# A change to a kernel

A Trainium2 kernel in raw Bass. Each change is traced through the code before it is run; then its result is given, and at the end why.

## The inputs

From the reference program:

~~~python
kernel_name = 'mk_flamingo_gated_d1_seqx_r8_8cf8cb'
~~~

The reference program's inputs, by name, type and shape:

~~~text
x: float32 [32, 64, 512]
ctx_1024: float32 [32, 64, 128]
g_xattn: float32 [1]
g_ffn: float32 [1]
L0_xattn_Wq: float32 [64, 64]
L0_xattn_Wk: float32 [64, 64]
L0_xattn_Wv: float32 [64, 64]
L0_xattn_Wskip: float32 [64, 64]
L0_ffn_kernel: bool [512, 512]
L0_ffn_scale: float32 []
~~~

## The kernel

This version passes the check below.

~~~python
from contextlib import ExitStack
import concourse.bass as bass
from concourse import mybir
F32 = mybir.dt.float32
F16 = mybir.dt.float16
U8 = mybir.dt.uint8
ALU = mybir.AluOpType
ACT = mybir.ActivationFunctionType
AX_X = mybir.AxisListType.X
P = 128
EPS = 1e-5
def live(count):
    return not isinstance(count, int) or count > 0
def flamingo_gated_block(nc, x, ctx, g_xattn, g_ffn, Wq, Wk, Wv, Wskip, signs, scale, out):
    B, C, N = x.shape
    M = ctx.shape[2]
    PAIRS = B * C // P
    NT = N // P
    WARM_UP = 7
    assert 2 * C == P and M == P and N == 4 * P and PAIRS % 2 == 0 and PAIRS >= 8
    x_pairs = x.rearrange("(t b) c n -> (b c) t n", b=2)
    ctx_pairs = ctx.rearrange("(t b) c m -> (b c) t m", b=2)
    out_pairs = out.rearrange("(t b) c n -> (b c) t n", b=2)
    halves = [slice(0, C), slice(C, 2 * C)]
    with ExitStack() as stack:
        def sbuf(name, shape, dtype=F32):
            return stack.enter_context(nc.sbuf_tensor(name, shape, dtype))
        def bank(name, shape):
            return stack.enter_context(nc.psum_tensor(name, shape, F32))
        def sem(name):
            return stack.enter_context(nc.semaphore(name))
        ident = sbuf("ident", [P, P])
        minus_half = sbuf("minus_half", [P, 2])
        wq_sb = sbuf("wq_sb", [C, C])
        wk_sb = sbuf("wk_sb", [C, C])
        wskip_twice = sbuf("wskip_twice", [C, 2, C])
        wv_twice = sbuf("wv_twice", [C, 2, C])
        gates = sbuf("gates", [P, 4])
        tanh_gates = sbuf("tanh_gates", [P, 2])
        ffn_gain = sbuf("ffn_gain", [P, 1])
        signs_raw = sbuf("signs_raw", [P, NT, N], U8)
        signs_sb = sbuf("signs_sb", [P, NT, N], F16)
        score_w = sbuf("score_w", [P, P])
        skip_w = sbuf("skip_w", [P, P])
        value_w = sbuf("value_w", [P, P])
        x_all = sbuf("x_all", [P, PAIRS, N])
        ctx_in = sbuf("ctx_in", [P, 2, M])
        keys_values = sbuf("keys_values", [P, 2, 2, P])
        up = sbuf("up", [P, 2, N])
        x1 = sbuf("x1", [P, 2, N])
        minus_max = sbuf("minus_max", [P, 2, NT])
        sums = sbuf("sums", [P, 2, NT])
        inv_sums = sbuf("inv_sums", [P, 2, NT])
        probs = sbuf("probs", [P, 2, 2, NT, M])
        probs_t = sbuf("probs_t", [P, 2, 2, N])
        moments = sbuf("moments", [P, 2, 6])
        mean_var = sbuf("mean_var", [P, 2, 2])
        var_eps = sbuf("var_eps", [P, 2])
        minus_mean = sbuf("minus_mean", [P, 2])
        rstd = sbuf("rstd", [P, 2])
        shift = sbuf("shift", [P, 2])
        x1_normed = sbuf("x1_normed", [P, NT, P])
        turned_hi = sbuf("turned_hi", [P, NT, P], F16)
        turned_lo = sbuf("turned_lo", [P, NT, P], F16)
        ps_scores = [bank(f"ps_scores{b}", [P, NT, M]) for b in range(2)]
        ps_probs_t = [bank(f"ps_probs_t{b}", [P, N]) for b in range(2)]
        ps_attn = bank("ps_attn", [P, N])
        ps_turned = bank("ps_turned", [P, NT, P])
        ps_ffn = bank("ps_ffn", [P, N])
        ps_kv = bank("ps_kv", [P, 4, P])
        setup_banks = [b[:, 0, :] for b in (ps_scores[0], ps_turned)] + [ps_probs_t[1][:, 0:C]]
        score_w_loaded = sem("score_w_loaded")
        w_loaded = sem("w_loaded")
        gates_loaded = sem("gates_loaded")
        signs_loaded = sem("signs_loaded")
        x_loaded = [sem(f"x_loaded{k}") for k in range(2)]
        ctx_loaded = [sem(f"ctx_loaded{k}") for k in range(2)]
        stored = sem("stored")
        consts_set = sem("consts_set")
        ident_ready = sem("ident_ready")
        tanh_ready = sem("tanh_ready")
        gain_ready = sem("gain_ready")
        w_products = sem("w_products")
        w_ready = sem("w_ready")
        first_keys_made = sem("first_keys_made")
        first_keys_ready = sem("first_keys_ready")
        signs_ready = sem("signs_ready")
        kv_made = sem("kv_made")
        attn_made = sem("attn_made")
        ffn_made = sem("ffn_made")
        x1_turned = sem("x1_turned")
        kv_ready = sem("kv_ready")
        up_ready = sem("up_ready")
        hi_ready = sem("hi_ready")
        probs_t0_ready = sem("probs_t0_ready")
        probs_t1_ready = sem("probs_t1_ready")
        lo_ready = sem("lo_ready")
        x_measured = sem("x_measured")
        x1_ready = sem("x1_ready")
        x1_measured = sem("x1_measured")
        out_ready = sem("out_ready")
        x1_normed_ready = sem("x1_normed_ready")
        scores_made = sem("scores_made")
        max_ready = sem("max_ready")
        exp_ready = sem("exp_ready")
        inv_ready = sem("inv_ready")
        probs_ready = sem("probs_ready")
        probs_turned = sem("probs_turned")
        aggregated = sem("aggregated")
        stats_ready = sem("stats_ready")
        rstd_made = sem("rstd_made")
        norm_ready = sem("norm_ready")
        moments_seen = sem("moments_seen")
        norm_seen = sem("norm_seen")
        block = stack.enter_context(nc.Block())
        def norms_in(t):
            if isinstance(t, int):
                return slice(0 if t + 2 < PAIRS else 1, 2 if t >= 1 else 1)
            return slice(0, 2)
        @block.sync
        def _(sp):
            def load_x(t, par):
                if live(t - 1):
                    sp.wait_ge(x_measured, t - 1)
                sp.dma_start(x_all[:, t, :], x_pairs[:, t, :]).then_inc(x_loaded[par], 16)
            def load_ctx(t, par):
                if live(t - 1):
                    sp.wait_ge(kv_made, t - 1)
                sp.dma_start(ctx_in[:, par, :], ctx_pairs[:, t, :]).then_inc(ctx_loaded[par], 16)
            def load(t, par):
                load_x(t, par)
                load_ctx(t, par)
            def store(t):
                sp.wait_ge(out_ready, t + 1)
                sp.dma_start(out_pairs[:, t, :], x_all[:, t, :]).then_inc(stored, 16)
            load_x(0, 0)
            sp.dma_start(wk_sb[:, :], Wk).then_inc(score_w_loaded, 16)
            sp.dma_start(wq_sb[:, :], Wq).then_inc(score_w_loaded, 16)
            load_ctx(0, 0)
            load_x(1, 1)
            twice = [C, 2, C]
            sp.dma_start(wv_twice[:, :, :], Wv[:, None, :].broadcast_to(twice)).then_inc(w_loaded, 16)
            sp.dma_start(wskip_twice[:, :, :], Wskip[:, None, :].broadcast_to(twice)).then_inc(w_loaded, 16)
            load_ctx(1, 1)
            sp.dma_start(signs_raw[:, :, :], signs.rearrange("(k p) f -> p k f", p=P)).then_inc(signs_loaded, 16)
            LAG = 7
            for t in range(2, LAG):
                load(t, t % 2)
            with sp.Fori(LAG, PAIRS - 2, 2) as t:
                for odd in range(2):
                    load(t + odd, (LAG + odd) % 2)
                    store(t + odd - LAG)
            for t in range(PAIRS - 1, PAIRS):
                load(t, t % 2)
            for t in range(PAIRS - 1 - LAG, PAIRS):
                store(t)
            sp.wait_ge(stored, 16 * PAIRS)
        @block.tensor
        def _(pe):
            def kv(t, par):
                pe.wait_ge(ctx_loaded[par], 16 * (t // 2 + 1) if isinstance(t, int) else (t - par) * 8 + 16)
                if live(t):
                    pe.wait_ge(kv_ready, t)
                pe.matmul(ps_kv[:, 0, :], score_w[:, :], ctx_in[:, par, :], start=True, stop=True)
                pe.matmul(ps_kv[:, 1, :], ctx_in[:, par, :], value_w[:, :], start=True, stop=True).then_inc(kv_made, 1)
            def first_keys():
                pe.wait_ge(ctx_loaded[0], 16)
                pe.wait_ge(w_ready, 1)
                pe.matmul(ps_kv[:, 0, :], score_w[:, :], ctx_in[:, 0, :], start=True, stop=True).then_inc(first_keys_made, 1)
            def first_values():
                pe.wait_ge(w_ready, 3)
                pe.matmul(ps_kv[:, 1, :], ctx_in[:, 0, :], value_w[:, :], start=True, stop=True).then_inc(kv_made, 1)
            def keep_warm(count):
                for _ in range(count):
                    pe.matmul(ps_ffn[:, 0:P], ident[:, :], ident[:, :], start=True, stop=True)
            def scores(t, b, par):
                if b == 0:
                    pe.wait_ge(up_ready, t + 1)
                    if live(t):
                        pe.wait_ge(kv_ready, t + 1)
                    else:
                        pe.wait_ge(first_keys_ready, 1)
                if live(2 * t + b - 1):
                    pe.wait_ge(exp_ready, 2 * t + b - 1)
                half = halves[b]
                for j in range(NT):
                    mm = pe.matmul(ps_scores[b][:, j, :], up[half, par, j * P:(j + 1) * P],
                                   keys_values[half, par, 0, :], start=True, stop=True)
                mm.then_inc(scores_made, 1)
            def values(t, par):
                pe.wait_ge(probs_t0_ready, t + 1)
                pe.wait_ge(probs_t1_ready, t + 1)
                for b, half in enumerate(halves):
                    mm = pe.matmul(ps_attn[half, :], keys_values[:, par, 1, half], probs_t[:, par, b, :],
                                   start=False, stop=True, skip_group_check=True)
                mm.then_inc(attn_made, 1)
            def ffn(t):
                pe.wait_ge(hi_ready, t + 1)
                pe.wait_ge(lo_ready, t + 1)
                if live(t):
                    pe.wait_ge(out_ready, t)
                for part in (turned_hi, turned_lo):
                    for k in range(NT):
                        mm = pe.matmul(ps_ffn[:, :], part[:, k, :], signs_sb[:, k, :],
                                       start=part is turned_hi and k == 0, stop=part is turned_lo and k == NT - 1)
                mm.then_inc(ffn_made, 1)
            def skip(t, par):
                if live(t):
                    pe.wait_ge(x1_ready, t)
                pe.matmul(ps_attn[:, :], skip_w[:, :], up[:, par, :], start=True, stop=False, skip_group_check=True)
            def turn_probs(t, b, par):
                pe.wait_ge(probs_ready, 2 * t + b + 1)
                for j in range(NT):
                    mm = pe.transpose(ps_probs_t[b][:, j * P:(j + 1) * P], probs[:, par, b, j, :], ident[:, :])
                mm.then_inc(probs_turned, 1)
            def turn_x1(t):
                pe.wait_ge(x1_normed_ready, t + 1)
                for k in range(NT):
                    mm = pe.transpose(ps_turned[:, k, :], x1_normed[:, k, :], ident[:, :])
                mm.then_inc(x1_turned, 1)
            def step(t, par, peeled=True):
                now = not peeled or 0 <= t < PAIRS
                before = not peeled or 1 <= t <= PAIRS
                if now:
                    scores(t, 0, par)
                if before:
                    turn_probs(t - 1, 1, 1 - par)
                if now:
                    scores(t, 1, par)
                if not peeled or t >= 3:
                    ffn(t - 3)
                if before:
                    values(t - 1, 1 - par)
                if not peeled or 2 <= t <= PAIRS + 1:
                    turn_x1(t - 2)
                if not peeled or t + 1 < PAIRS:
                    kv(t + 1, 1 - par)
                if now:
                    turn_probs(t, 0, par)
                    skip(t, par)
            pe.wait_ge(ident_ready, 2)
            keep_warm(WARM_UP)
            pe.wait_ge(score_w_loaded, 32)
            for b, half in enumerate(halves):
                mm = pe.matmul(setup_banks[0][half, half], wk_sb[:, :], wq_sb[:, :], start=True, stop=True)
            mm.then_inc(w_products, 1)
            keep_warm(2)
            first_keys()
            scores(0, 0, 0)
            pe.wait_ge(w_loaded, 32)
            for k, w in ((1, wv_twice), (2, wskip_twice)):
                pe.transpose(setup_banks[k][:, 0:C], w[:, :, :].rearrange("o b c -> o (b c)"),
                             ident[0:C, 0:C]).then_inc(w_products, 1)
            scores(0, 1, 0)
            first_values()
            skip(0, 0)
            kv(1, 1)
            keep_warm(4)
            scores(1, 0, 1)
            turn_probs(0, 0, 0)
            scores(1, 1, 1)
            turn_probs(0, 1, 0)
            kv(2, 0)
            values(0, 0)
            turn_probs(1, 0, 1)
            skip(1, 1)
            step(2, 0)
            pe.wait_ge(signs_ready, 1)
            for t in range(3, 5):
                step(t, t % 2)
            with pe.Fori(5, PAIRS - 2, 2) as t:
                for odd in range(2):
                    step(t + odd, (1 + odd) % 2, peeled=False)
            for t in range(PAIRS - 1, PAIRS + 3):
                step(t, t % 2)
        @block.scalar
        def _(act):
            def head(t):
                act.wait_ge(x1_turned, t + 1)
                if live(t):
                    act.wait_ge(ffn_made, t)
                nc.scalar.activation(turned_hi[:, :, :], ps_turned[:, :, :], ACT.Copy).then_inc(hi_ready, 1)
            def exponentials(t, b, par):
                act.wait_ge(max_ready, 2 * t + b + 1)
                for j in range(NT):
                    last = nc.scalar.activation(probs[:, par, b, j, :], ps_scores[b][:, j, :], ACT.Exp,
                                                bias=minus_max[:, b, j:j + 1], accum_out=sums[:, b, j:j + 1])
                last.then_inc(exp_ready, 1)
            def copy_kv(t, par):
                act.wait_ge(kv_made, t + 1)
                if live(t - 1):
                    act.wait_ge(attn_made, t - 1)
                nc.scalar.activation(keys_values[:, par, :, :], ps_kv[:, 0:2, :], ACT.Copy).then_inc(kv_ready, 1)
            def normalize(t, par):
                act.wait_ge(norm_ready, t + 1)
                nc.scalar.activation(up[:, par, :], x_all[:, t, :], ACT.Identity, bias=shift[:, 0:1],
                                     scale=rstd[:, 0:1]).then_inc(up_ready, 1)
            def copy_probs(t, par):
                act.wait_ge(probs_turned, 2 * t + 1)
                if live(t - 1):
                    act.wait_ge(attn_made, t - 1)
                nc.scalar.activation(probs_t[:, par, 0, :], ps_probs_t[0][:, :], ACT.Copy).then_inc(probs_t0_ready, 1)
            def step(t, par, peeled=True):
                now = not peeled or 0 <= t < PAIRS
                if now:
                    exponentials(t, 0, par)
                    exponentials(t, 1, par)
                if not peeled or t + 1 < PAIRS:
                    normalize(t + 1, 1 - par)
                    copy_kv(t + 1, 1 - par)
                if not peeled or 2 <= t <= PAIRS + 1:
                    head(t - 2)
                if now:
                    copy_probs(t, par)
            normalize(0, 0)
            act.wait_ge(first_keys_made, 1)
            nc.scalar.activation(keys_values[:, 0, 0, :], ps_kv[:, 0, :], ACT.Copy).then_inc(first_keys_ready, 1)
            act.wait_ge(gates_loaded, 48)
            nc.scalar.activation(tanh_gates[:, :], gates[:, 0:2], ACT.Tanh).then_inc(tanh_ready, 1)
            normalize(1, 1)
            exponentials(0, 0, 0)
            act.wait_ge(kv_made, 1)
            nc.scalar.activation(keys_values[:, 0, 1, :], ps_kv[:, 1, :], ACT.Copy).then_inc(kv_ready, 1)
            copy_kv(1, 1)
            exponentials(0, 1, 0)
            normalize(2, 0)
            copy_probs(0, 0)
            exponentials(1, 0, 1)
            exponentials(1, 1, 1)
            copy_kv(2, 0)
            copy_probs(1, 1)
            step(2, 0)
            with act.Fori(3, PAIRS - 2, 2) as t:
                for odd in range(2):
                    step(t + odd, (1 + odd) % 2, peeled=False)
            for t in range(PAIRS - 1, PAIRS + 2):
                step(t, t % 2)
        @block.vector
        def _(dve):
            def rest(t):
                dve.wait_ge(hi_ready, t + 1)
                nc.vector.tensor_tensor(turned_lo[:, :, :], ps_turned[:, :, :], turned_hi[:, :, :],
                                        ALU.subtract).then_inc(lo_ready, 1)
            def maxima(t, b):
                dve.wait_ge(scores_made, 2 * t + b + 1)
                nc.vector.tensor_reduce(minus_max[:, b, :], ps_scores[b][:, :, :], AX_X, ALU.max,
                                        negate=True).then_inc(max_ready, 1)
            def measure_x(t, par):
                dve.wait_ge(x_loaded[par], 16 * (t // 2 + 1) if isinstance(t, int) else (t - par) * 8 + 16)
                nc.vector.bn_stats(moments[:, 0, :], x_all[:, t, :]).then_inc(x_measured, 1)
            def residual(t, par):
                if live(t - 1):
                    dve.wait_ge(out_ready, t - 1)
                dve.wait_ge(attn_made, t + 1)
                nc.vector.tensor_tensor(x1[:, par, :], ps_attn[:, :], x_all[:, t, :], ALU.add).then_inc(x1_ready, 1)
            def measure_x1(t, par):
                dve.wait_ge(x1_ready, t + 1)
                nc.vector.bn_stats(moments[:, 1, :], x1[:, par, :]).then_inc(x1_measured, 1)
            def statistics(t):
                cols = norms_in(t)
                if cols.start == 0:
                    dve.wait_ge(x_measured, t + 3)
                if cols.stop == 2:
                    dve.wait_ge(x1_measured, t)
                if live(t + 2):
                    dve.wait_ge(norm_ready, t + 2)
                dve.sem_inc(moments_seen, 1)
                if cols.start == 0:
                    last = nc.vector.bn_aggr(mean_var[:, 0, :], moments[:, 0, :])
                if cols.stop == 2:
                    last = nc.vector.bn_aggr(mean_var[:, 1, :], moments[:, 1, :])
                last.then_inc(aggregated, 1)
                dve.wait_ge(aggregated, t + 3)
                nc.vector.tensor_scalar(minus_mean[:, cols], mean_var[:, cols, 0], -1.0, None, ALU.mult)
                nc.vector.tensor_scalar(var_eps[:, cols], mean_var[:, cols, 1], EPS, None,
                                        ALU.add).then_inc(stats_ready, 1)
            def invert(t, b):
                if live(2 * t + b - 1):
                    dve.wait_ge(probs_ready, 2 * t + b - 1)
                dve.wait_ge(exp_ready, 2 * t + b + 1)
                nc.vector.reciprocal(inv_sums[:, b, :], sums[:, b, :]).then_inc(inv_ready, 1)
            def result(t, par):
                dve.wait_ge(ffn_made, t + 1)
                nc.vector.scalar_tensor_tensor(out=x_all[:, t, :], in0=ps_ffn[:, :], scalar=ffn_gain[:, 0:1],
                                               in1=x1[:, par, :], op0=ALU.mult, op1=ALU.add).then_inc(out_ready, 1)
            def copy_probs(t, par):
                dve.wait_ge(probs_turned, 2 * t + 2)
                if live(t - 1):
                    dve.wait_ge(attn_made, t - 1)
                nc.vector.tensor_copy(probs_t[:, par, 1, :], ps_probs_t[1][:, :]).then_inc(probs_t1_ready, 1)
            def step(t, par, peeled=True):
                now = not peeled or 0 <= t < PAIRS
                before = not peeled or 1 <= t <= PAIRS
                if now:
                    maxima(t, 0)
                if before:
                    copy_probs(t - 1, 1 - par)
                if now:
                    maxima(t, 1)
                    invert(t, 0)
                if not peeled or t + 2 < PAIRS:
                    measure_x(t + 2, par)
                if not peeled or t >= 3:
                    result(t - 3, 1 - par)
                if before:
                    residual(t - 1, 1 - par)
                if now:
                    invert(t, 1)
                if before:
                    measure_x1(t - 1, 1 - par)
                if not peeled or 2 <= t <= PAIRS + 1:
                    rest(t - 2)
                if not peeled or t <= PAIRS:
                    statistics(t)
            def block_diagonal(w, k):
                dve.wait_ge(w_products, k + 1)
                for half in halves:
                    last = nc.vector.tensor_scalar(w[half, half], setup_banks[k][half, half if k == 0 else slice(0, C)],
                                                   tanh_gates[half, 0:1] if k else float(C) ** -0.5, None, ALU.mult)
                last.then_inc(w_ready, 1)
            nc.vector.memset(minus_half[:, :], -0.5).then_inc(consts_set, 1)
            for w in (score_w, skip_w, value_w):
                nc.vector.memset(w[:, :], 0.0).then_inc(consts_set, 1)
            step(-2, 0)
            dve.wait_ge(consts_set, 4)
            block_diagonal(score_w, 0)
            step(-1, 1)
            dve.wait_ge(tanh_ready, 1)
            nc.vector.tensor_tensor(ffn_gain[:, :], tanh_gates[:, 1:2], gates[:, 2:3], ALU.mult).then_inc(gain_ready, 1)
            maxima(0, 0)
            block_diagonal(value_w, 1)
            block_diagonal(skip_w, 2)
            dve.wait_ge(gain_ready, 1)
            maxima(0, 1)
            measure_x(2, 0)
            statistics(0)
            invert(0, 0)
            invert(0, 1)
            maxima(1, 0)
            maxima(1, 1)
            copy_probs(0, 0)
            invert(1, 0)
            measure_x(3, 1)
            residual(0, 0)
            invert(1, 1)
            measure_x1(0, 0)
            statistics(1)
            step(2, 0)
            with dve.Fori(3, PAIRS - 4, 2) as t:
                for odd in range(2):
                    step(t + odd, (1 + odd) % 2, peeled=False)
            for t in range(PAIRS - 3, PAIRS + 3):
                step(t, t % 2)
        @block.gpsimd
        def _(pool):
            def norm_factors(t):
                cols = norms_in(t)
                pool.wait_ge(stats_ready, t + 3)
                if live(t + 2) and (not isinstance(t, int) or t + 1 < PAIRS):
                    pool.wait_ge(up_ready, t + 2)
                nc.gpsimd.tensor_tensor(rstd[:, cols], var_eps[:, cols], minus_half[:, cols],
                                        ALU.pow).then_inc(rstd_made, 1)
                pool.wait_ge(rstd_made, t + 3)
                nc.gpsimd.tensor_tensor(shift[:, cols], minus_mean[:, cols], rstd[:, cols],
                                        ALU.mult).then_inc(norm_ready, 1)
            def normalize_x1(t, par):
                pool.wait_ge(norm_ready, t + 4)
                if live(t):
                    pool.wait_ge(x1_turned, t)
                pool.sem_inc(norm_seen, 1)
                nc.gpsimd.tensor_scalar(x1_normed[:, :, :].rearrange("p k n -> p (k n)"), x1[:, par, :],
                                        rstd[:, 1:2], shift[:, 1:2], ALU.mult, ALU.add).then_inc(x1_normed_ready, 1)
            def divide(t, b, par):
                pool.wait_ge(inv_ready, 2 * t + b + 1)
                nc.gpsimd.tensor_tensor(probs[:, par, b, :, :], probs[:, par, b, :, :],
                                        inv_sums[:, b, :, None].broadcast_to([P, NT, M]),
                                        ALU.mult).then_inc(probs_ready, 1)
            def step(t, par, peeled=True):
                if not peeled or 0 <= t < PAIRS:
                    divide(t, 0, par)
                    divide(t, 1, par)
                if not peeled or t <= PAIRS:
                    norm_factors(t)
                if not peeled or 1 <= t <= PAIRS:
                    normalize_x1(t - 1, 1 - par)
            nc.gpsimd.memset(ident[:, :], 0.0).then_inc(ident_ready, 1)
            pool.wait_ge(ident_ready, 1)
            nc.gpsimd.affine_select(out=ident[:, :], in_=ident[:, :], compare_op=ALU.not_equal, fill=1.0, base=0,
                                    pattern=[[-1, P]], channel_multiplier=1).then_inc(ident_ready, 1)
            for k, scalar in enumerate((g_xattn, g_ffn, scale)):
                pool.dma_start(gates[:, k:k + 1], scalar[None, :].broadcast_to([P, 1])).then_inc(gates_loaded, 16)
            pool.wait_ge(consts_set, 1)
            step(-2, 0)
            step(-1, 1)
            pool.wait_ge(signs_loaded, 16)
            for k in range(NT):
                last = nc.gpsimd.tensor_scalar(signs_sb[:, k, :], signs_raw[:, k, :], 2.0, -1.0, ALU.mult, ALU.add)
            last.then_inc(signs_ready, 1)
            norm_factors(0)
            divide(0, 0, 0)
            divide(0, 1, 0)
            step(1, 1)
            step(2, 0)
            with pool.Fori(3, PAIRS - 4, 2) as t:
                for odd in range(2):
                    step(t + odd, (1 + odd) % 2, peeled=False)
            for t in range(PAIRS - 3, PAIRS + 2):
                step(t, t % 2)
_INS = ["x", "ctx_1024", "g_xattn", "g_ffn", "L0_xattn_Wq", "L0_xattn_Wk", "L0_xattn_Wv", "L0_xattn_Wskip",
        "L0_ffn_kernel", "L0_ffn_scale"]
def kernel(**inputs):
    import numpy as np
    import concourse.bacc as bacc
    from concourse.bass_utils import run_bass_kernel_spmd as run
    nc = bacc.Bacc("TRN2", target_bir_lowering=False, num_devices=1)
    arrays, args = {}, []
    for name in _INS:
        a = np.ascontiguousarray(inputs[name])
        arrays[f"in_{name}"] = a
        args.append(nc.dram_tensor(f"in_{name}", a.shape, mybir.dt.from_np(a.dtype), kind="ExternalInput").ap())
    shape = inputs["x"].shape
    args.append(nc.dram_tensor("out", shape, F32, kind="ExternalOutput").ap())
    flamingo_gated_block(nc, *args)
    return run(nc, [arrays], core_ids=[0]).results[0]["out"]
~~~

## The check

Each version is built for the chip and then run in the instruction-level simulator with its race detector on. The run must end, and the outputs must be finite and agree with the reference within bounds. A version can fail by a data race, a semaphore race, a deadlock, NaN or inf, wrong values, a read of memory that it has not written, or a refusal by the build. The simulator fills memory that was never written with NaN and refuses most reads of bytes that still belong to an earlier tile.

## Change 1, to the kernel above

~~~diff
--- before.py
+++ after.py
@@ -16,6 +16,7 @@
     M = ctx.shape[2]
     PAIRS = B * C // P
     NT = N // P
+    LAST = PAIRS - 1
     WARM_UP = 7
     assert 2 * C == P and M == P and N == 4 * P and PAIRS % 2 == 0 and PAIRS >= 8
     x_pairs = x.rearrange("(t b) c n -> (b c) t n", b=2)
@@ -68,6 +69,7 @@
         ps_turned = bank("ps_turned", [P, NT, P])
         ps_ffn = bank("ps_ffn", [P, N])
         ps_kv = bank("ps_kv", [P, 4, P])
+        ps_last_ffn = ps_scores[0][:, :, :].rearrange("p k m -> p (k m)")
         setup_banks = [b[:, 0, :] for b in (ps_scores[0], ps_turned)] + [ps_probs_t[1][:, 0:C]]
         score_w_loaded = sem("score_w_loaded")
         w_loaded = sem("w_loaded")
@@ -87,6 +89,7 @@
         signs_ready = sem("signs_ready")
         kv_made = sem("kv_made")
         attn_made = sem("attn_made")
+        head_used = sem("head_used")
         ffn_made = sem("ffn_made")
         x1_turned = sem("x1_turned")
         kv_ready = sem("kv_ready")
@@ -194,16 +197,18 @@
                     mm = pe.matmul(ps_attn[half, :], keys_values[:, par, 1, half], probs_t[:, par, b, :],
                                    start=False, stop=True, skip_group_check=True)
                 mm.then_inc(attn_made, 1)
+            def ffn_part(t, part, sums_to, made):
+                turned, ready = ((turned_hi, hi_ready), (turned_lo, lo_ready))[part]
+                pe.wait_ge(ready, t + 1)
+                for k in range(NT):
+                    mm = pe.matmul(sums_to[:, :], turned[:, k, :], signs_sb[:, k, :],
+                                   start=part == 0 and k == 0, stop=part == 1 and k == NT - 1)
+                mm.then_inc(made, 1)
             def ffn(t):
-                pe.wait_ge(hi_ready, t + 1)
-                pe.wait_ge(lo_ready, t + 1)
                 if live(t):
                     pe.wait_ge(out_ready, t)
-                for part in (turned_hi, turned_lo):
-                    for k in range(NT):
-                        mm = pe.matmul(ps_ffn[:, :], part[:, k, :], signs_sb[:, k, :],
-                                       start=part is turned_hi and k == 0, stop=part is turned_lo and k == NT - 1)
-                mm.then_inc(ffn_made, 1)
+                ffn_part(t, 0, ps_ffn, head_used)
+                ffn_part(t, 1, ps_ffn, ffn_made)
             def skip(t, par):
                 if live(t):
                     pe.wait_ge(x1_ready, t)
@@ -271,14 +276,33 @@
             with pe.Fori(5, PAIRS - 2, 2) as t:
                 for odd in range(2):
                     step(t + odd, (1 + odd) % 2, peeled=False)
-            for t in range(PAIRS - 1, PAIRS + 3):
-                step(t, t % 2)
+            scores(LAST, 0, 1)
+            turn_probs(LAST - 1, 1, 0)
+            scores(LAST, 1, 1)
+            ffn(LAST - 3)
+            values(LAST - 1, 0)
+            turn_probs(LAST, 0, 1)
+            turn_x1(LAST - 2)
+            skip(LAST, 1)
+            turn_probs(LAST, 1, 1)
+            pe.wait_ge(out_ready, LAST - 2)
+            ffn_part(LAST - 2, 0, ps_ffn, head_used)
+            values(LAST, 1)
+            ffn_part(LAST - 2, 1, ps_ffn, ffn_made)
+            turn_x1(LAST - 1)
+            pe.wait_ge(out_ready, LAST - 1)
+            ffn_part(LAST - 1, 0, ps_ffn, head_used)
+            pe.wait_ge(lo_ready, LAST)
+            turn_x1(LAST)
+            ffn_part(LAST - 1, 1, ps_ffn, ffn_made)
+            ffn_part(LAST, 0, ps_last_ffn, head_used)
+            ffn_part(LAST, 1, ps_last_ffn, ffn_made)
         @block.scalar
         def _(act):
             def head(t):
                 act.wait_ge(x1_turned, t + 1)
                 if live(t):
-                    act.wait_ge(ffn_made, t)
+                    act.wait_ge(head_used, t)
                 nc.scalar.activation(turned_hi[:, :, :], ps_turned[:, :, :], ACT.Copy).then_inc(hi_ready, 1)
             def exponentials(t, b, par):
                 act.wait_ge(max_ready, 2 * t + b + 1)
@@ -333,12 +357,18 @@
             with act.Fori(3, PAIRS - 2, 2) as t:
                 for odd in range(2):
                     step(t + odd, (1 + odd) % 2, peeled=False)
-            for t in range(PAIRS - 1, PAIRS + 2):
-                step(t, t % 2)
+            exponentials(LAST, 0, 1)
+            exponentials(LAST, 1, 1)
+            copy_probs(LAST, 1)
+            head(LAST - 2)
+            head(LAST - 1)
+            head(LAST)
         @block.vector
         def _(dve):
             def rest(t):
                 dve.wait_ge(hi_ready, t + 1)
+                if live(t):
+                    dve.wait_ge(ffn_made, t)
                 nc.vector.tensor_tensor(turned_lo[:, :, :], ps_turned[:, :, :], turned_hi[:, :, :],
                                         ALU.subtract).then_inc(lo_ready, 1)
             def maxima(t, b):
@@ -379,9 +409,9 @@
                     dve.wait_ge(probs_ready, 2 * t + b - 1)
                 dve.wait_ge(exp_ready, 2 * t + b + 1)
                 nc.vector.reciprocal(inv_sums[:, b, :], sums[:, b, :]).then_inc(inv_ready, 1)
-            def result(t, par):
+            def result(t, par, product=ps_ffn):
                 dve.wait_ge(ffn_made, t + 1)
-                nc.vector.scalar_tensor_tensor(out=x_all[:, t, :], in0=ps_ffn[:, :], scalar=ffn_gain[:, 0:1],
+                nc.vector.scalar_tensor_tensor(out=x_all[:, t, :], in0=product[:, :], scalar=ffn_gain[:, 0:1],
                                                in1=x1[:, par, :], op0=ALU.mult, op1=ALU.add).then_inc(out_ready, 1)
             def copy_probs(t, par):
                 dve.wait_ge(probs_turned, 2 * t + 2)
@@ -449,8 +479,27 @@
             with dve.Fori(3, PAIRS - 4, 2) as t:
                 for odd in range(2):
                     step(t + odd, (1 + odd) % 2, peeled=False)
-            for t in range(PAIRS - 3, PAIRS + 3):
+            for t in range(PAIRS - 3, LAST):
                 step(t, t % 2)
+            maxima(LAST, 0)
+            copy_probs(LAST - 1, 0)
+            maxima(LAST, 1)
+            invert(LAST, 0)
+            result(LAST - 3, 0)
+            invert(LAST, 1)
+            residual(LAST - 1, 0)
+            measure_x1(LAST - 1, 0)
+            copy_probs(LAST, 1)
+            statistics(LAST)
+            rest(LAST - 2)
+            residual(LAST, 1)
+            measure_x1(LAST, 1)
+            statistics(LAST + 1)
+            result(LAST - 2, 1)
+            rest(LAST - 1)
+            rest(LAST)
+            result(LAST - 1, 0)
+            result(LAST, 1, ps_last_ffn)
         @block.gpsimd
         def _(pool):
             def norm_factors(t):
~~~

### Trace

1. Hunks in order.
- `LAST = PAIRS - 1`, and `ps_last_ffn`, a flattened view of bank ps_scores[0].
- A new semaphore `head_used`.
- PE `ffn` is split into `ffn_part(0)` (turned_hi, increments head_used) and `ffn_part(1)` (turned_lo, increments ffn_made). The `out_ready` wait now comes first.
- The PE tail is written out by hand. It touches ps_scores, ps_probs_t, ps_attn, ps_turned and ps_ffn.
- ACT `head` waits on head_used instead of ffn_made. The ACT tail is written out, with copy_probs before the heads.
- DVE `rest` gains a wait on ffn_made, and `result` gains a `product` argument.
- The DVE tail from step LAST on is written out, with a new order of result, residual, rest and statistics.

2. Steady state, turned_hi. `head(t)` waits `x1_turned >= t+1` and `head_used >= t`. ffn_part(t-1, 0) is the t-th increment of head_used, so PE has read turned_hi for block t-1. Does rest(t-1) on DVE also finish its read of turned_hi first? PE issues turn_x1(t) after ffn(t-1), whose second part waits `lo_ready >= t`. So x1_turned t+1 implies that rest(t-1) is done, and ps_turned is covered by that same chain.

3. Steady state, turned_lo. rest(t) overwrites it after `dve.wait_ge(ffn_made, t)`, and that value is given by ffn_part(t-1, 1). In a DVE step t, rest(t-2) waits ffn_made t-2, while result(t-3), earlier in the same step, already needed ffn_made t-2. No new blocking arises.

4. Steady state, ps_ffn. ffn(t) waits `out_ready >= t`, so result(t-1) has read the bank. Part 0 starts the group with k == 0 and part 1 continues it; nothing else writes ps_ffn between them. The PE reads in step t still need hi_ready and lo_ready t-2 for ffn(t-3), from head and rest of step t-1. The order stands.

5. PE tail, with PAIRS = 8 as a sample, LAST = 7. The Fori covers steps 5 and 6. Then come scores(7,0), turn_probs(6,1), scores(7,1), ffn(4), values(6), turn_probs(7,0), turn_x1(5), skip(7), turn_probs(7,1). turn_probs(7,0) rewrites ps_probs_t[0] after values(6) waited probs_t0_ready 7. turn_probs(7,1) rewrites bank 1 after the same call waited probs_t1_ready 7. skip(7) waits x1_ready 7, from residual(6). Next, `pe.wait_ge(out_ready, LAST - 2)` needs 5, which is result(4).

6. ACT tail: exponentials(7,0), exponentials(7,1), copy_probs(7), head(5), head(6), head(7). copy_probs(7) waits probs_turned 15 and attn_made 6, both from PE instructions that precede any wait on head(5). head(5) waits x1_turned 6 and head_used 5. No cycle here.

7. DVE tail, count of out_ready. Its only increment is `.then_inc(out_ready, 1)` in `result`. Step t issues result(t-3) from t = 3 on. For PAIRS = 8 the Fori from 3 to PAIRS - 4 = 4 makes one trip, steps 3 and 4. The Python loop `range(PAIRS - 3, LAST)` makes steps 5 and 6. So steps 3 to 6 issue result(0) to result(3), giving out_ready 4. The written-out tail issues `result(LAST - 3, 0)` = result(4), giving 5.

8. residual(LAST-1) = residual(6): `if live(t - 1): dve.wait_ge(out_ready, t - 1)` waits 5. result(4) stands before it. It passes once attn_made reaches 7, which values(6) gives.

9. Then measure_x1(6), copy_probs(7), statistics(7), rest(5). statistics(7) waits x1_measured 7 and norm_ready 9; pool's norm_factors(6) gives the latter. rest(5) waits hi_ready 6 and ffn_made 5, both available.

10. Does `residual(LAST, 1)` meet its wait? With t = 7, live(6) is true, so DVE waits `out_ready >= 6`. The value stands at 5. The sixth increment belongs to result(5), which is `result(LAST - 2, 1)`. The tail reads:
`residual(LAST, 1)`, `measure_x1(LAST, 1)`, `statistics(LAST + 1)`, `result(LAST - 2, 1)`.
The producer is three calls later on the same in-order queue. DVE stands at this wait and can never reach the increment. In general the value is LAST - 2 and the wait asks for LAST - 1, whatever PAIRS is. In the earlier step form, step t + 1 ran result(t-2) before residual(t), so this wait was met there.

11. Could another engine raise out_ready? Sync, PE, ACT and pool only wait on it or never name it. PE goes on through ffn_part(5,0), values(7) and ffn_part(5,1), then turn_x1(6). After that, `pe.wait_ge(out_ready, LAST - 1)` asks for 6 and stops as well. Sync stops at store(5). ACT can finish head(6) but then waits for x1_turned 8. Every engine still at work waits behind DVE.

12. The remaining places. ps_last_ffn reuses ps_scores[0], whose exponentials(7,0) finished before probs_ready 15; PE waited for that in turn_probs(7,0). Its shape is [128, 512] fp32, one 2 KiB bank, a legal matmul output. turn_x1(7) is guarded by hi_ready 7 in ffn_part(6,0) and by `pe.wait_ge(lo_ready, LAST)`. The `product` operand is a single PSUM input beside x1 in SBUF, so it is legal for VectorE. None of these fails before the stop.

13. Weighing. Up to the stop, the accesses traced are ordered: turned_hi, turned_lo, ps_turned, ps_probs_t and ps_attn. The wait in residual(LAST) guards x1[:, 1] against result(LAST-2), and the new order puts the guarded read behind the guard. The stop does not depend on timing and occurs on every schedule. The forecast is a deadlock on DVE at `out_ready >= LAST - 1`, with the rest of the kernel stalled behind it.

Verdict before the run: it deadlocks (chance of passing: 2 in 100).

### Result

The version deadlocked.

~~~text
DeadlockException: Deadlock detected!
simulate(): machine quiescent with 7 timeline(s) still parked — deadlock:
  Core 0: DVE waits for an instruction of its own.
  The program has branches, so an instruction said to be still to come may never run.
  Core 0: DVE is stuck at I-1150 (EventSemaphore, just before kernel.py:385): out_ready (Sem132) is 13 and must be >= 14. DVE I-1162 (TensorScalarPtr, kernel.py:414) would add 1, but comes 7 instructions after this wait, on the same engine; 2 more instructions would add to it.
  Core 0: PE is stuck at I-596 (EventSemaphore, just before kernel.py:204): out_ready (Sem132) is 13 and must be >= 14. DVE I-1162 (TensorScalarPtr, kernel.py:414) would add 1, but comes 7 instructions after I-1150, where DVE is stuck; 2 more instructions would add to it.
  Core 0: SP is stuck at I-173 (DMACopy, kernel.py:138): out_ready (Sem132) is 13 and must be >= 14. DVE I-1162 (TensorScalarPtr, kernel.py:414) would add 1, but comes 7 instructions after I-1150, where DVE is stuck; 2 more instructions would add to it.
  Core 0: PL is stuck at I-1326 (TensorTensor, kernel.py:510): stats_ready (Sem141) is 18 and must be >= 19. DVE I-1160 (TensorScalarPtr, kernel.py:405) would add 1, but comes 6 instructions after I-1150, where DVE is stuck.
  Core 0: ACT is stuck at I-788 (EventSemaphore, just before kernel.py:306): x1_turned (Sem122) is 15 and must be >= 16. PE I-606 (Matmult, kernel.py:224) would add 1, but comes 9 instructions after I-596, where PE is stuck.
~~~

## Trying a fix

Step 10 found it: with LAST = 15, DVE's wait for `out_ready` 14 at 13 is `residual(LAST, 1)`, and I-1162 is `result(LAST - 2, 1)`. That result must come first, because it reads the `x1[:, 1]` that the residual overwrites; the wait stays.

~~~diff
--- before.py
+++ after.py
@@ -493,9 +493,9 @@
             statistics(LAST)
             rest(LAST - 2)
+            result(LAST - 2, 1)
             residual(LAST, 1)
             measure_x1(LAST, 1)
+            rest(LAST - 1)
             statistics(LAST + 1)
-            result(LAST - 2, 1)
-            rest(LAST - 1)
             rest(LAST)
             result(LAST - 1, 0)
~~~

`result(LAST - 2, 1)` needs only `rest(LAST - 2)`, `values(LAST, 1)` and PE's earlier waits, so `out_ready` reaches 14. Moving `rest(LAST - 1)` before `statistics(LAST + 1)` restores the steps' order: `norm_factors(LAST + 1)` then rewrites `rstd` and `shift` after `normalize_x1(LAST - 1)` is known to have read them. That rest needs nothing from these statistics, so no cycle appears. An ordering fault hidden in the unreached tail is the remaining risk. Chance of passing: 88 in 100.

The patched version passed the check.

The pass confirms that with `result(LAST - 2, 1)` first, every wait in the tail is met; it was not run on a chip. The patch cures the hang and keeps the guard. It gives up `residual(LAST, 1)` ahead of that result, and `statistics(LAST + 1)` now also waits behind `rest(LAST - 1)`. That second move was not tested alone, so its need is not proven.

## Why change 1 failed

An engine that waits on a count which only a later instruction of its own queue can raise never gets past the wait. That follows from the order of the calls; the Trainium skill's page on PSUM states that VectorE's queue is strict FIFO, so a chip would hang too. Before the change, `step` called `result(t - 3, 1 - par)` before `residual(t - 1, 1 - par)`, so each x1 slot was read, and the increment issued, before the residual that rewrites it.

The trace in hindsight. Step 10 decided it: the wait stands three calls ahead of its own increment. Steps 7 and 10 counted 5 against 6 for a sample PAIRS of 8, the same `LAST - 2` against `LAST - 1` that the message shows. Step 11's stops match the message for PE, SP and ACT. The trace did not examine the order of Pool's rewrite of `rstd` and `shift` after `normalize_x1(LAST - 1)`; the patched version orders it by the place of `rest(LAST - 1)`, and no run shows whether that was needed. Step 12's claims on `ps_last_ffn` and `turn_x1(LAST)` are supported by the patched version, which keeps those lines and passes.

To carry over. When a shared step is unrolled into a hand-ordered tail, count for each helper's hidden wait how many increments stand before it on the same engine, at the new position. If a wait then needs a count that only a later call of its own queue can raise, the order is a certain hang.
